# A change to a kernel

A Trainium2 kernel in Tile for eight cores. Each change is traced through the code before it is run; then its result is given, and at the end why.

## The inputs

From the reference program:

~~~python
kernel_name = 'mk_xattn_ffn_d1_seqx_r8_f5a9f1'
~~~

The reference program's inputs, by name, type and shape, before any split over the cores:

~~~text
x: bfloat16 [16, 256, 128]
ctx_1024: bfloat16 [16, 64, 128]
L0_xattn_Wk: bfloat16 [128, 128]
L0_xattn_Wv: bfloat16 [128, 128]
L0_xattn_bv: bfloat16 [128]
L0_xattn_Wq: bfloat16 [128, 128]
L0_xattn_bq: bfloat16 [128]
L0_xattn_Wo: bfloat16 [128, 128]
L0_xattn_bo: bfloat16 [128]
L0_ffn_Wr: bfloat16 [128, 8]
L0_ffn_br: bfloat16 [8]
L0_ffn_W1: bfloat16 [8, 128, 512]
L0_ffn_b1: bfloat16 [8, 512]
L0_ffn_g1: bfloat16 [8, 512]
L0_ffn_be1: bfloat16 [8, 512]
L0_ffn_W2: bfloat16 [8, 512, 128]
L0_ffn_b2: bfloat16 [8, 128]
L0_ffn_g2: bfloat16 [8, 128]
L0_ffn_be2: bfloat16 [8, 128]
~~~

## The kernel

This version passes the check below.

~~~python
import ml_dtypes
import numpy as np
from concourse import mybir
from concourse.libnrt import (
    PhysicalAddress,
    get_dma_mask_from_physical,
    logical_to_physical_core_id,
)
BF = mybir.dt.bfloat16
F16 = mybir.dt.float16
F32 = mybir.dt.float32
U32 = mybir.dt.uint32
AF = mybir.ActivationFunctionType
ALU = mybir.AluOpType
AX = mybir.AxisListType
ET = mybir.EngineType
EPS = 1e-5
CHIP = ("core_a", "core_b", "hbm")
def input_shard_spec():
    return {"x": (CHIP, None, None), "ctx_1024": (CHIP, None, None)}
def _route(arm, src_rank, dst_rank):
    base = arm.logical - arm.logical % 8
    s = logical_to_physical_core_id(base + src_rank, arm.node_id_4, trn_type="TRN2")
    d = logical_to_physical_core_id(base + dst_rank, arm.node_id_4, trn_type="TRN2")
    return PhysicalAddress.from_phys(d, node_id=arm.node_id_4), get_dma_mask_from_physical(s, d)
def kernel(tc, ins, outs):
    nc = tc.nc
    pe, act, dve, pool, sp = nc.tensor, nc.scalar, nc.vector, nc.gpsimd, nc.sync
    W = {k: ins["L0_ffn_" + k] for k in ("Wr", "br", "W1", "b1", "g1", "be1", "W2", "b2", "g2", "be2")}
    A = {k: ins["L0_xattn_" + k] for k in ("Wk", "Wv", "bv", "Wq", "bq", "Wo", "bo")}
    blob = np.zeros((128, 128 * 3 + 12 + 512), np.float32)
    eye = np.eye(128, dtype=np.float32)
    blob[:, 0:128] = eye
    blob[:, 128:256] = eye
    blob[127, 128:256] = -1.0
    blob[:, 255] = 0.0
    blob[0, 256 + 127] = 1.0
    for j in range(4):
        blob[j, 384 + j] = 1.0
        blob[j, 388 + j] = -1.0
        blob[4 + j, 388 + j] = 1.0
        blob[j, 396 + 128 * j:524 + 128 * j] = 1.0
    cdram = nc.inline_tensor(blob.astype(ml_dtypes.bfloat16), name="consts_bf")
    sb_cm = tc.sbuf_pool(name="sb", bufs=1)
    wk_cm = tc.sbuf_pool(name="wk", bufs=2)
    ps_cm = tc.psum_pool(name="ps", bufs=1)
    with sb_cm as sb, wk_cm as wk, ps_cm as ps:
        def T(shape, dt, name):
            return sb.tile(shape, dt, name=name)
        def PS(tag, shape, dt, name):
            return ps.tile(shape, dt, name=name, tag=tag, bufs={"z": 3, "h": 2, "a": 1, "s": 1, "m": 1}[tag])
        C = T([128, 908], BF, "C")
        IB = C[:, 0:128]
        X = T([128, 2, 2, 128], BF, "X")
        CTX = T([128, 128], BF, "CTX")
        WK, WQ, WV, WO = (T([128, 128], BF, n) for n in ("WK", "WQ", "WV", "WO"))
        W1 = T([128, 8, 512], BF, "W1")
        W2 = T([128, 8, 4, 128], BF, "W2")
        W1p = T([128, 8, 512], BF, "W1p")
        W2p = T([128, 8, 4, 128], BF, "W2p")
        GBR = T([16, 512], BF, "GBR")
        BQ = T([128, 2], BF, "BQ")
        BO = T([1, 128], BF, "BO")
        BR = T([1, 8], BF, "BR")
        WR = T([128, 8], BF, "WR")
        G2R = T([8, 128], BF, "G2R")
        FR = T([128, 2, 128], BF, "FR")
        B2R = T([8, 2, 128], BF, "B2R")
        ones = T([128, 128], BF, "ones")
        dve.memset(ones[:], 1.0)
        junk = T([128, 512], BF, "junk")
        dve.memset(junk[:], 0.0)
        IH = T([128, 128], F16, "IH")
        sp.dma_start(out=X[:], in_=ins["x"][:, :, :].rearrange("b (p a) d -> p b a d", a=2))
        act.dma_start(out=WQ[:], in_=A["Wq"][:, :])
        sp.dma_start(out=C[:, 0:396], in_=cdram[:, 0:396])
        act.dma_start(out=WK[:], in_=A["Wk"][:, :])
        act.preload_act_table_set("natural_log_exp_and_others")
        sp.dma_start(out=CTX[:], in_=ins["ctx_1024"][:, :, :].rearrange("b c d -> (b c) d"))
        sp.dma_start(out=WO[:], in_=A["Wo"][:, :])
        sp.dma_start(out=WV[:], in_=A["Wv"][:, :])
        pool.dma_start(out=BQ[:, 0:1], in_=A["bq"][:].rearrange("(p o) -> p o", o=1))
        pool.dma_start(out=BO[:], in_=A["bo"][:].rearrange("(o p) -> o p", o=1))
        pool.dma_start(out=BQ[:, 1:2], in_=A["bv"][:].rearrange("(p o) -> p o", o=1))
        pool.dma_start(out=GBR[0:8, :], in_=W["g1"][:, :])
        pool.dma_start(out=GBR[8:16, :], in_=W["be1"][:, :])
        pool.dma_start(out=W1p[127:128, :, :], in_=W["b1"][:, :].rearrange("(o e) f -> o e f", o=1))
        for e in range(0, 8, 2):
            sp.dma_start(out=W1[:, e:e + 2, :], in_=W["W1"][e:e + 2, :, :].rearrange("e d f -> d e f"))
            if e == 2:
                sp.dma_start(out=W2[:, 0:2], in_=W["W2"][0:2, :, :].rearrange("e (f c) d -> f e c d", c=4))
        for e in range(2, 8, 2):
            sp.dma_start(out=W2[:, e:e + 2], in_=W["W2"][e:e + 2, :, :].rearrange("e (f c) d -> f e c d", c=4))
        pool.dma_start(out=WR[:], in_=W["Wr"][:, :])
        pool.dma_start(out=BR[:], in_=W["br"][:].rearrange("(o p) -> o p", o=1))
        pool.memset(B2R[:], 0.0)
        pool.dma_start(out=C[:, 396:908], in_=cdram[:, 396:908])
        pool.memset(FR[:], 0.0)
        pool.dma_start(out=B2R[4:8], in_=W["b2"][:, :].rearrange("(g j) d -> j g d", g=2))
        pool.dma_start(out=G2R[:], in_=W["g2"][:, :])
        pool.dma_start(out=FR[4:8], in_=W["g2"][:, :].rearrange("(g j) d -> j g d", g=2))
        pool.dma_start(out=FR[8:12], in_=W["be2"][:, :].rearrange("(g j) d -> j g d", g=2))
        iota = T([128, 8], F32, "iota")
        pool.iota(iota[:], pattern=[[1, 8]], base=0, channel_multiplier=0, allow_small_or_imprecise_dtypes=True)
        eps1 = T([128, 1], F32, "eps1")
        dve.memset(eps1[:], EPS)
        xaT = T([128, 2, 256], F16, "xaT")
        dve.memset(xaT[:], 1.0)
        xnT = T([128, 4, 128], F16, "xnT")
        dve.memset(xnT[:], 1.0)
        VO = T([128, 2, 2, 128], F16, "VO")
        dve.memset(VO[:], 0.0)
        O512 = T([128, 32], BF, "O512")
        dve.memset(O512[:], 1.0 / 512)
        O128 = T([128, 32], BF, "O128")
        dve.memset(O128[:], 1.0 / 128)
        ONEH = T([1, 128], F16, "ONEH")
        dve.memset(ONEH[:], 1.0)
        jp = PS("z", [128, 512], F32, "jp")
        def warm(n, w=512, jp=jp):
            for _ in range(n):
                pe.matmul(jp[:, 0:w], lhsT=junk[:, 0:128], rhs=junk[:, 0:w], start=True, stop=True)
        XA = T([128, 4, 128], F16, "XA")
        XN = T([128, 4, 128], F16, "XN")
        st1 = T([128, 4, 6], F32, "st1")
        mv1 = T([128, 4, 2], F32, "mv1")
        lv1 = T([128, 4], F32, "lv1")
        rs1 = T([128, 4], F32, "rs1")
        P = T([128, 2, 2, 64], F16, "P")
        psm = T([128, 4], F32, "psm")
        nmx = T([128, 4], F32, "nmx")
        rinv = T([128, 4], F32, "rinv")
        PT = T([128, 2, 128], F16, "PT")
        X2 = T([128, 4, 128], F32, "X2")
        st2 = T([128, 4, 6], F32, "st2")
        mv2 = T([128, 4, 2], F32, "mv2")
        lv2s = T([128, 4], F32, "lv2s")
        rs2 = T([128, 4], F32, "rs2")
        def bn(b, src, st):
            for a in range(2):
                dve.bn_stats(st[:, 2 * b + a, :], src(2 * b + a))
        def ag(b, st, mv):
            for i in (2 * b, 2 * b + 1):
                dve.bn_aggr(mv[:, i, :], st[:, i, :])
        def rstd(b, mv, lv, rs):
            r = slice(2 * b, 2 * b + 2)
            act.activation(lv[:, r], mv[:, r, 1], AF.Ln, bias=eps1[:, 0:1])
            act.activation(rs[:, r], lv[:, r], AF.Exp, scale=-0.5)
        def norm(b, out, src, mv, rs):
            for i in (2 * b, 2 * b + 1):
                dve.tensor_scalar(out[:, i, :], src(i), mv[:, i, 0:1], rs[:, i:i + 1], op0=ALU.subtract, op1=ALU.mult)
        def turn(b, src, dst, tag="h"):
            tp = PS(tag, [128, 2, 128], F16, "tp")
            for a in range(2):
                pe.transpose(tp[:, a, :], src[:, 2 * b + a, :], IH[:])
            return lambda: act.copy(dst, tp[0:127, :, :])
        xs = lambda i: X[:, i // 2, i % 2, :]
        x2s = lambda i: X2[:, i, :]
        W1P = {}
        def prep_w1(e, tag="z"):
            w1_p = PS(tag, [128, 512], F32, "w1_p")
            pe.matmul(w1_p[:], lhsT=C[:, 128:256], rhs=W1[:, e, :], start=True, stop=True)
            return lambda eng=act.copy: eng(W1p[0:127, e, :], w1_p[0:127, :])
        GB = T([128, 8, 4, 2], BF, "GB")
        def prep_gb():
            gb_p = PS("m", [128, 4, 16], BF, "gb_p")
            for c in range(4):
                pe.transpose(gb_p[:, c, :], GBR[:, c::4], IB[0:16, 0:16])
            dve.tensor_copy(GB[:].rearrange("p e c s -> p c s e"), gb_p[:].rearrange("p c (s e) -> p c s e", s=2))
        def prep_w2(e):
            pool.tensor_tensor(W2p[:, e], W2[:, e], GB[:, e, :, 0:1].broadcast_to([128, 4, 128]), op=ALU.mult)
        CDB = T([128, 2, 4, 128], BF, "CDB")
        MSP = [T([128, 2, 128], BF, f"MSP{k}") for k in range(2)]
        MK = T([8, 4], F32, "MK")
        CDRP = {}
        CDc = T([128, 2, 2, 4], BF, "CDc")
        def rows_a(g):
            cd_p = PS("a", [128, 4, 2], F32, "cd_p")
            for j in range(4):
                for c in range(4):
                    pe.matmul(cd_p[:, j, :], lhsT=W2[:, 4 * g + j, c, :], rhs=GB[:, 4 * g + j, c, :], start=c == 0, stop=c == 3)
            act.copy(CDc[:, g].rearrange("p s j -> p j s"), cd_p[:])
        def rows_c():
            CDRP[0] = PS("a", [8, 2, 128], BF, "cdr_p")
            for g in range(2):
                pe.transpose(CDRP[0][:, g, :], CDc[:, g].rearrange("p s j -> p (s j)"), IB)
        CDR = T([8, 2, 128], BF, "CDR")
        def rows_d():
            dve.tensor_tensor(CDR[:], CDRP[0][:], B2R[:], op=ALU.add)
        def rows_e(j):
            dve.tensor_scalar(CDB[0:8, :, j, :], CDR[:], MK[:, j:j + 1], None, op0=ALU.mult)
        G2T = T([128, 8], F32, "G2T")
        DG = T([128, 8, 128], BF, "DG")
        def prep_g2t():
            g2_p = PS("s", [128, 8], BF, "g2_p")
            pe.transpose(g2_p[:], G2R[:], IB[0:8, 0:8])
            dve.tensor_copy(G2T[:], g2_p[:])
        def prep_dg(e):
            pool.tensor_scalar(DG[:, e, :], IB, G2T[:, e:e + 1], None, op0=ALU.mult)
        WRp = T([128, 8], F16, "WRp")
        def prep_wr():
            wr_p = PS("s", [128, 8], F32, "wr_p")
            pe.matmul(wr_p[:], lhsT=C[:, 128:256], rhs=WR[:], start=True, stop=False)
            pe.matmul(wr_p[:], lhsT=C[0:1, 256:384], rhs=BR[0:1, :], start=False, stop=True)
            dve.tensor_copy(WRp[:], wr_p[:])
        LG = T([128, 4, 8], F32, "LG")
        mx8 = T([128, 4, 8], F32, "mx8")
        ix8 = T([128, 4, 8], U32, "ix8")
        ixf = T([128, 4, 2], F32, "ixf")
        dl = T([128, 4], F32, "dl")
        ex = T([128, 4], F32, "ex")
        gk = T([128, 4, 2], F32, "gk")
        exq = T([128, 4], F32, "exq")
        geq = T([128, 4, 2, 8], F32, "geq")
        gate = T([128, 4, 8], F32, "gate")
        CM = T([128, 2, 2, 2, 128], BF, "CM")
        gte = T([128, 4, 2, 8], F32, "gte")
        def router(part):
            if part == 0:
                lg_p = PS("m", [128, 4, 8], F32, "lg_p")
                for i in range(4):
                    pe.matmul(lg_p[:, i, :], lhsT=xnT[:, i, :], rhs=WRp[:], start=True, stop=True)
                dve.tensor_copy(LG[:], lg_p[:])
            elif part == 1:
                for i in range(4):
                    dve.max(mx8[:, i, :], LG[:, i, :])
                for i in range(4):
                    dve.max_index(ix8[:, i, :], mx8[:, i, :], LG[:, i, :])
                dve.tensor_tensor(dl[:], mx8[:, :, 1], mx8[:, :, 0], op=ALU.subtract)
                dve.tensor_copy(ixf[:], ix8[:, :, 0:2])
            elif part == 2:
                act.activation(ex[:], dl[:], AF.Exp)
                dve.tensor_tensor(geq[:], iota[:].rearrange("p (a k e) -> p a k e", a=1, k=1).broadcast_to([128, 4, 2, 8]), ixf[:].rearrange("p a (k e) -> p a k e", e=1).broadcast_to([128, 4, 2, 8]), op=ALU.is_equal)
                dve.tensor_scalar(exq[:], ex[:], 1.0, None, op0=ALU.add)
            elif part == 3:
                dve.reciprocal(gk[:, :, 0], exq[:])
            elif part == 4:
                dve.tensor_tensor(gk[:, :, 1], gk[:, :, 0], ex[:], op=ALU.mult)
            elif part == 5:
                dve.tensor_tensor(gte[:], geq[:], gk[:].rearrange("p a (k e) -> p a k e", e=1).broadcast_to([128, 4, 2, 8]), op=ALU.mult)
            elif part == 6:
                dve.tensor_tensor(gate[:], gte[:, :, 0, :], gte[:, :, 1, :], op=ALU.add)
            else:
                for g in range(2):
                    dve.tensor_copy(CM[:, :, g, :, 8:12], gate[:, :, 4 * g:4 * g + 4].rearrange("p (b a) e -> p b a e", b=2))
        OUT = [T([128, 2, 128], BF, f"OUT{b}") for b in range(2)]
        RCV = [T([128, 7, 256], BF, f"RCV{b}") for b in range(2)]
        H, HQ, Z, ST, ACC, WW, WWQ, VEE, R1, R2, S2, MSB, PR, GC = ({} for _ in range(14))
        def mm1(i, hc):
            b, e = i // 8, i % 8
            xr = xnT[:, 2 * b:2 * b + 2, :].rearrange("p a t -> p (a t)")
            if hc == 0:
                H[i] = wk.tile([128, 4, 256], BF, name="H", bufs=4)
                HQ[i] = wk.tile([128, 4, 256], BF, name="HQ", bufs=4)
            hp = PS("h", [128, 2, 256], F32, "hp")
            for k in range(2):
                pe.matmul(hp[:, k, :], lhsT=W1p[:, e, 2 * hc + k::4], rhs=xr, start=True, stop=True)
            act.activation(H[i][:, 2 * hc:2 * hc + 2, :], hp[:], AF.Relu)
        def sq(i, hc):
            hs = slice(2 * hc, 2 * hc + 2)
            eng = pool if hc == 0 and 3 <= i < 15 else dve
            eng.tensor_tensor(HQ[i][:, hs, :], H[i][:, hs, :], H[i][:, hs, :], op=ALU.mult)
        HS, HQS = {}, {}
        def pair(i):
            HS[i] = wk.tile([128, 2, 256], BF, name="HS", bufs=3)
            dve.tensor_tensor(HS[i][:], H[i][:, 0:2, :], H[i][:, 2:4, :], op=ALU.add)
        def pairq(i):
            HQS[i] = wk.tile([128, 2, 256], BF, name="HQS", bufs=3)
            dve.tensor_tensor(HQS[i][:], HQ[i][:, 0:2, :], HQ[i][:, 2:4, :], op=ALU.add)
        def mm2(i):
            g, j, e = i // 4, i % 4, i % 8
            if j % 2 == 0:
                Z[g, j // 2] = PS("z", [128, 2, 256], F32, "zt")
            z = Z[g, j // 2]
            for c in range(4):
                pe.matmul(z[:, j % 2, :], lhsT=W2p[:, e, c, :], rhs=H[i][:, c, :], start=c == 0 and j % 2 == 0, stop=False)
        def stat(i):
            g, j = i // 4, i % 4
            if j == 0:
                ST[g] = PS("s", [128, 2, 2, 4, 32], F32, "st")
            n = 4 if i == 15 else 2
            for s, src in ((0, H[i] if i == 15 else HS[i]), (1, HQ[i] if i == 15 else HQS[i])):
                for t in range(2):
                    for c in range(n):
                        pe.matmul(ST[g][:, t, s, j, :], lhsT=src[:, c, 128 * t:128 * t + 128], rhs=O512[:], start=c == 0, stop=c == n - 1)
        def s1a(g):
            st = ST[g][:, :, :, :, 0]
            MSB[g] = MSP[g % 2]
            msq = wk.tile([128, 2, 4], F32, name="msq")
            ve = wk.tile([128, 2, 4], F32, name="ve")
            lv = wk.tile([128, 2, 4], F32, name="lv")
            VEE[g] = wk.tile([128, 2, 4], F32, name="vee")
            m = wk.tile([128, 2, 4], F32, name="m")
            dve.tensor_copy(m[:], st[:, :, 0, :])
            dve.tensor_tensor(msq[:], m[:], m[:], op=ALU.mult)
            dve.scalar_tensor_tensor(ve[:], st[:, :, 1, :], EPS, msq[:], op0=ALU.add, op1=ALU.subtract)
            dve.tensor_scalar(ve[:], ve[:], EPS, None, op0=ALU.max)
            S1[g] = m, ve, lv
        S1 = {}
        def s1c(g):
            m, ve, lv = S1[g]
            act.activation(lv[:], ve[:], AF.Ln)
            act.activation(MSB[g][:, :, 4:8], lv[:], AF.Exp, scale=0.5)
            dve.tensor_copy(MSB[g][:, :, 0:4], m[:])
            dve.tensor_scalar(VEE[g][:], ve[:], EPS, None, op0=ALU.mult)
        def s1b(g):
            r1_p = PS("m", [128, 2, 128], BF, "r1_p")
            for t in range(2):
                pe.transpose(r1_p[:, t, :], MSB[g][:, t, :], IB)
            R1[g] = wk.tile([128, 256], BF, name="R1")
            dve.tensor_copy(R1[g][:], r1_p[:].rearrange("p t d -> p (t d)"))
        def s2u(g, k):
            for j in (2 * k, 2 * k + 1):
                pe.matmul(Z[g, k][:, j % 2, :], lhsT=CDB[:, g % 2, j, :], rhs=R1[g][:], start=False, stop=j % 2 == 1)
        def s2a(g, k, e1=act, e2=dve):
            if k == 0:
                WW[g] = wk.tile([128, 4, 256], BF, name="WW")
                WWQ[g] = wk.tile([128, 4, 256], BF, name="WWQ")
            ks = slice(2 * k, 2 * k + 2)
            if e1 is act:
                act.activation(WW[g][:, ks, :], Z[g, k][:], AF.Relu)
            else:
                dve.tensor_scalar(WW[g][:, ks, :], Z[g, k][:], 0.0, None, op0=ALU.max)
            if e2 is act:
                act.activation(WWQ[g][:, ks, :], WW[g][:, ks, :], AF.Square)
            else:
                e2.tensor_tensor(WWQ[g][:, ks, :], WW[g][:, ks, :], WW[g][:, ks, :], op=ALU.mult)
        def s2b(g):
            S2[g] = PS("m", [128, 2, 2, 4, 32], F32, "s2")
            for j in range(4):
                for s, src in ((0, WW[g]), (1, WWQ[g])):
                    for t in range(2):
                        pe.matmul(S2[g][:, t, s, j, :], lhsT=src[:, j, 128 * t:128 * t + 128], rhs=O128[:], start=True, stop=True)
        LV2, MU2 = {}, {}
        def s2c(g):
            s2 = S2[g][:, :, :, :, 0]
            msq2 = wk.tile([128, 2, 4], F32, name="msq2")
            v2 = wk.tile([128, 2, 4], F32, name="v2")
            LV2[g] = wk.tile([128, 2, 4], F32, name="lv2")
            MU2[g] = wk.tile([128, 2, 4], F32, name="mu2")
            dve.tensor_copy(MU2[g][:], s2[:, :, 0, :])
            dve.tensor_tensor(msq2[:], MU2[g][:], MU2[g][:], op=ALU.mult)
            dve.tensor_tensor(v2[:], s2[:, :, 1, :], msq2[:], op=ALU.subtract)
            dve.scalar_tensor_tensor(v2[:], v2[:], 0.0, VEE[g][:], op0=ALU.max, op1=ALU.add)
            V2[g] = v2
        V2 = {}
        CMF = {g: T([128, 2, 4], F32, f"CMF{g}") for g in (2, 3)}
        def s2l(g):
            act.activation(LV2[g][:], V2[g][:], AF.Ln)
            act.activation(LV2[g][:], LV2[g][:], AF.Exp, scale=-0.5)
        def s2d(g):
            b, gg = g // 2, g % 2
            cm = CM[:, b, gg]
            gsl = gate[:, 2 * b:2 * b + 2, 4 * gg:4 * gg + 4]
            if g >= 2:
                dve.tensor_tensor(CMF[g][:], LV2[g][:], gsl, op=ALU.mult)
                dve.scalar_tensor_tensor(cm[:, :, 4:8], CMF[g][:], -1.0, MU2[g][:], op0=ALU.mult, op1=ALU.mult)
                return
            dve.tensor_tensor(cm[:, :, 0:4], LV2[g][:], gsl, op=ALU.mult)
            dve.scalar_tensor_tensor(cm[:, :, 4:8], cm[:, :, 0:4], -1.0, MU2[g][:], op0=ALU.mult, op1=ALU.mult)
        def s2e(g):
            r2_p = PS("m", [128, 2, 128], BF, "r2_p")
            for t in range(2):
                pe.transpose(r2_p[:, t, :], CM[:, g // 2, g % 2, t, :], IB)
            R2[g] = wk.tile([128, 256], BF, name="R2")
            dve.tensor_copy(R2[g][:], r2_p[:].rearrange("p t d -> p (t d)"))
        BCF = {}
        def s2f(g):
            BCF[g] = wk.tile([128, 4, 256], BF, name="BCF")
            row = tc.dram_tile([4, 256], BF, name=f"row{g}")
            sp.dma_start(out=row[:, :], in_=R2[g][0:4, :])
            sp.dma_start(out=BCF[g][:], in_=row[:, :].rearrange("(o j) t -> o j t", o=1).broadcast_to([128, 4, 256]))
        def s3d(g, k, eng=dve):
            if k == 0:
                PR[g] = wk.tile([128, 4, 256], BF, name="PR")
            ks = slice(2 * k, 2 * k + 2)
            eng.tensor_tensor(PR[g][:, ks, :], BCF[g][:, ks, :], WW[g][:, ks, :], op=ALU.mult)
        def s3b(g, k):
            gg, b = g % 2, g // 2
            if k == 0:
                if gg == 0:
                    ACC[b] = PS("a", [128, 2, 128], F32, "acc")
                for t in range(2):
                    pe.matmul(ACC[b][:, t, :], lhsT=R2[g][:, 128 * t:128 * t + 128], rhs=FR[:, gg, :], start=gg == 0 and t == 0, stop=False)
            for t in range(2):
                for j in (2 * k, 2 * k + 1):
                    pe.matmul(ACC[b][:, t, :], lhsT=PR[g][:, j, 128 * t:128 * t + 128], rhs=DG[:, 4 * gg + j, :], start=False, stop=gg == 1 and j == 3 and t == 1)
            if gg == 1 and k == 1:
                dve.tensor_tensor(OUT[b][:], ACC[b][:], X2[:, 2 * b:2 * b + 2, :], op=ALU.add)
        Y = {}
        def scaled_a(g, u):
            for j in range(4):
                for t in range(2):
                    pe.matmul(u[t][:, j, :], lhsT=WW[g][:, j, 128 * t:128 * t + 128], rhs=DG[:, 4 * (g % 2) + j, :], start=True, stop=True)
            Y[g] = T([128, 2, 4, 128], BF, f"Y{g}")
            return u
        def scaled_b(g, u):
            dve.tensor_tensor(Y[g][:, 0], u[0][:], CMF[g][:, 0, :].rearrange("p (j d) -> p j d", d=1).broadcast_to([128, 4, 128]), op=ALU.mult)
            for j in range(4):
                act.mul(Y[g][:, 1, j, :], u[1][:, j, :], CMF[g][:, 1, j:j + 1])
        def fold(g):
            if g == 2:
                ACC[1] = PS("a", [128, 2, 128], F32, "acc")
            for t in range(2):
                pe.matmul(ACC[1][:, t, :], lhsT=R2[g][:, 128 * t:128 * t + 128], rhs=FR[:, g % 2, :], start=g == 2 and t == 0, stop=False)
        def scaled_c(g):
            for j in range(4):
                for t in range(2):
                    pe.matmul(ACC[1][:, t, :], lhsT=IB, rhs=Y[g][:, t, j, :], start=False, stop=g == 3 and j == 3 and t == 1)
        def nmax(b, t_p):
            dve.tensor_reduce(nmx[:, 2 * b:2 * b + 2], t_p[:], axis=AX.X, op=ALU.max, negate=True)
        def expo(b, t_p):
            for a in range(2):
                i = 2 * b + a
                act.activation(P[:, b, a, :], t_p[:, a, :], AF.Exp, bias=nmx[:, i:i + 1], accum_out=psm[:, i:i + 1])
        def scores(b, tag):
            t_p = PS(tag, [128, 2, 64], F32, "t_p")
            for a in range(2):
                pe.matmul(t_p[:, a, :], lhsT=xaT[:, b, 128 * a:128 * a + 128], rhs=MQ[:, 64 * b:64 * b + 64], start=True, stop=True)
            return t_p
        def ptrans(b, tag="h"):
            pt_p = PS(tag, [128, 128], F16, "pt_p")
            pe.transpose(pt_p[:], P[:, b].rearrange("p a k -> p (a k)"), IH[:])
            dve.tensor_copy(PT[:, b, :], pt_p[:])
            dve.reciprocal(rinv[:, 2 * b:2 * b + 2], psm[:, 2 * b:2 * b + 2])
        def attend(b, tag="s"):
            o_p = PS(tag, [128, 2, 128], F32, "o_p")
            pe.matmul(o_p[:], lhsT=PT[:, b, :], rhs=VO[:, b], start=True, stop=True)
            for a in range(2):
                i = 2 * b + a
                dve.scalar_tensor_tensor(X2[:, i, :], o_p[:, a, :], rinv[:, i:i + 1], X[:, b, a, :], op0=ALU.mult, op1=ALU.add)
        with tc.manual_schedule(engines={ET.PE, ET.Activation, ET.DVE, ET.Pool}):
            warm(6)
            bn(0, xs, st1)
            ag(0, st1, mv1)
            rstd(0, mv1, lv1, rs1)
            WQC = T([128, 128], F16, "WQC")
            dve.tensor_tensor(WQC[:, 0:127], WQ[:, 0:127], WQ[:, 127:128].broadcast_to([128, 127]), op=ALU.subtract)
            dve.bn_stats(st1[:, 2, :], X[:, 1, 0, :])
            dve.tensor_copy(IH[:], IB)
            dve.tensor_copy(WQC[:, 127:128], BQ[:, 0:1])
            norm(0, XA, xs, mv1, rs1)
            gt_p = PS("m", [128, 128], F32, "gt_p")
            pe.matmul(gt_p[:], lhsT=WK[:], rhs=WQC[:], start=True, stop=True)
            cT_p = PS("a", [128, 128], BF, "cT_p")
            pe.transpose(cT_p[:], CTX[:], IB)
            wo_p = PS("s", [128, 128], BF, "wo_p")
            pe.transpose(wo_p[:], WO[:], IB)
            GT = T([128, 128], F16, "GT")
            act.mul(GT[:], gt_p[:], float(1.0 / np.sqrt(128.0)))
            cdup = T([128, 2, 2, 64], BF, "cdup")
            act.copy(cdup[:], cT_p[:].rearrange("p (b o k) -> p b o k", b=2, o=1).broadcast_to([128, 2, 2, 64]))
            woT = T([128, 128], BF, "woT")
            dve.tensor_copy(woT[:], wo_p[:])
            x0 = turn(0, XA, xaT[0:127, 0, :].rearrange("p (a t) -> p a t", a=2))
            x0()
            m_p = PS("m", [128, 128], F32, "m_p")
            pe.matmul(m_p[:], lhsT=GT[:], rhs=cdup[:, :, 0, :], start=True, stop=True)
            dve.bn_stats(st1[:, 3, :], X[:, 1, 1, :])
            MQ = T([128, 128], F16, "MQ")
            dve.tensor_copy(MQ[:], m_p[:])
            hv_p = PS("h", [128, 128], F32, "hv_p")
            pe.matmul(hv_p[:], lhsT=WV[:], rhs=woT[:], start=True, stop=True)
            HV = T([128, 128], F16, "HV")
            act.copy(HV[:], hv_p[:])
            ag(1, st1, mv1)
            t0 = scores(0, "s")
            nmax(0, t0)
            rstd(1, mv1, lv1, rs1)
            vo_p = PS("a", [128, 2, 128], F32, "vo_p")
            for b in range(2):
                pe.matmul(vo_p[:, b, :], lhsT=cdup[:, b].rearrange("p a k -> p (a k)"), rhs=HV[:], start=True, stop=False)
                pe.matmul(vo_p[:, b, :], lhsT=ones[0:1, :], rhs=BO[0:1, :], start=False, stop=False)
                pe.matmul(vo_p[:, b, :], lhsT=BQ[:, 1:2].broadcast_to([128, 128]), rhs=woT[:], start=False, stop=True)
            expo(0, t0)
            norm(1, XA, xs, mv1, rs1)
            act.copy(VO[0:64, :, 0, :], vo_p[0:64, :, :])
            act.copy(VO[64:128, :, 1, :], vo_p[64:128, :, :])
            ptrans(0)
            w0 = prep_w1(0)
            w0()
            attend(0)
            x1 = turn(1, XA, xaT[0:127, 1, :].rearrange("p (a t) -> p a t", a=2))
            x1()
            w1 = prep_w1(1)
            w1()
            bn(0, x2s, st2)
            ag(0, st2, mv2)
            rstd(0, mv2, lv2s, rs2)
            dve.tensor_copy(MK[:], C[0:8, 388:392])
            w2 = prep_w1(2)
            prep_gb()
            warm(1)
            w2()
            t1 = scores(1, "m")
            norm(0, XN, x2s, mv2, rs2)
            warm(1)
            nmax(1, t1)
            n0 = turn(0, XN, xnT[0:127, 0:2, :])
            n0()
            prep_w2(0)
            prep_w2(1)
            w3 = prep_w1(3, "a")
            def sqs(i):
                if i >= 1:
                    pairq(i - 1)
                sq(i, 0)
                if i < 15:
                    sq(i, 1)
                    pair(i)
                else:
                    sq(i, 1)
            for e in range(2, 8):
                prep_w2(e)
            w3(dve.tensor_copy)
            for z0 in (MSP[0], MSP[1], CDB, CM):
                dve.memset(z0[:], 0.0)
            for i in range(16):
                q, r = i // 4, i % 4
                if q >= 1 and r == 1:
                    s1a(q - 1)
                mm1(i, 0)
                mm1(i, 1)
                if i == 0:
                    expo(1, t1)
                    prep_wr()
                if i == 1:
                    prep_g2t()
                if i == 2:
                    attend(1, "m")
                if 1 <= i < 5:
                    prep_w1(3 + i, "a")(dve.tensor_copy if i < 2 else act.copy)
                if i == 2:
                    bn(1, x2s, st2)
                    ag(1, st2, mv2)
                    rstd(1, mv2, lv2s, rs2)
                if q >= 1 and r == 1:
                    s1c(q - 1)
                if q >= 2 and r == 0:
                    s2l(q - 2)
                if r != 2 or q == 0:
                    sqs(i)
                if i == 2:
                    norm(1, XN, x2s, mv2, rs2)
                if 3 <= i < 7:
                    prep_dg(2 * i - 6)
                    prep_dg(2 * i - 5)
                if q >= 2 and r == 0:
                    s2d(q - 2)
                if i == 12:
                    s3d(0, 0)
                    s3d(0, 1)
                if i >= 1:
                    mm2(i - 1)
                if q >= 2 and r == 1:
                    s2e(q - 2)
                    s2f(q - 2)
                if i == 13:
                    s3b(0, 0)
                if q >= 1 and r == 2:
                    s1b(q - 1)
                    sqs(i)
                if i == 3:
                    n1 = turn(1, XN, xnT[0:127, 2:4, :], "m")
                    n1()
                if i == 1:
                    ptrans(1, "m")
                if i == 5:
                    rows_c()
                    rows_d()
                if i >= 1:
                    stat(i - 1)
                if i == 13:
                    s3b(0, 1)
                if i == 4:
                    router(0)
                if i == 5:
                    for j in range(4):
                        rows_e(j)
                    router(1)
                if i == 6:
                    router(2)
                    router(3)
                if 2 <= i < 4:
                    rows_a(i - 2)
                if q >= 1 and r == 2:
                    s2u(q - 1, 0)
                    s2a(q - 1, 0)
                    s2u(q - 1, 1)
                    s2a(q - 1, 1)
                if i == 7:
                    for part in (4, 5, 6, 7):
                        router(part)
                if i == 15:
                    s3d(1, 0, pool)
                    s3d(1, 1, pool)
                if q >= 1 and r == 3:
                    s2b(q - 1)
                    s2c(q - 1)
            mm2(15)
            stat(15)
            uz = PS("z", [128, 4, 128], F32, "uz")
            jq = uz[:].rearrange("p j d -> p (j d)")
            s1a(3)
            s1c(3)
            s2l(2)
            s2d(2)
            u2 = scaled_a(2, [PS("h", [128, 4, 128], F32, "u_p") for t in range(2)])
            warm(2, 512, jq)
            s1b(3)
            s3b(1, 0)
            s3b(1, 1)
        o = outs[0][:, :, :].rearrange("(r b) (p a) d -> p r b (a d)", b=2, a=2)
        with tc.collective(replica_groups=[list(range(8))], shared_outs=[RCV[0][:], RCV[1][:]], sems=2) as cc:
            def send(arm, b):
                pa, mask = _route(arm, arm.logical % 8, 0)
                cc.remote_dma(RCV[b][:, arm.logical % 8 - 1], OUT[b][:].rearrange("p a d -> p (a d)"), remote_sem=cc.sems[b], pid=pa.pnc, routing_id=pa.rid, dma_engine_mask=mask)
            for arm in tc.SwitchCoreId([ET.Pool], n=256):
                if arm.logical % 8:
                    send(arm, 0)
                else:
                    cc.wait_entry_barrier(synchronizes=[RCV[0][:], RCV[1][:]])
            with tc.manual_schedule(engines={ET.PE, ET.Activation, ET.DVE, ET.Pool}):
                s2u(3, 0)
                s2u(3, 1)
                s2e(2)
                s2a(3, 0, act, act)
                s2a(3, 1, dve, dve)
                scaled_b(2, u2)
                u3 = scaled_a(3, [PS("s", [128, 4, 128], F32, "us"), uz])
                s2b(3)
                fold(2)
                scaled_c(2)
                jr = PS("h", [128, 512], F32, "jr")
                s2c(3)
                warm(2, 512, jr)
                s2l(3)
                s2d(3)
                s2e(3)
                scaled_b(3, u3)
                fold(3)
                scaled_c(3)
                dve.tensor_tensor(OUT[1][:], ACC[1][:], X2[:, 2:4, :], op=ALU.add)
            for arm in tc.SwitchCoreId([ET.Pool, ET.SP], n=256):
                if arm.logical % 8:
                    send(arm, 1)
                else:
                    total = sum(_route(arm, r, 0)[1].bit_count() for r in range(1, 8))
                    for b in range(2):
                        sp.dma_start(out=o[:, 0, b], in_=OUT[b][:].rearrange("p a d -> p (a d)"))
                        cc.wait_inc(cc.sems[b], total, acquire=[RCV[b][:]])
                        sp.dma_start(out=o[:, 1:8, b], in_=RCV[b][:])
~~~

## The check

Each version is built for the chip and then run in the instruction-level simulator with its race detector on. The run must end, and the outputs must be finite and agree with the reference within bounds. A version can fail by a data race, a semaphore race, a deadlock, NaN or inf, wrong values, a read of memory that it has not written, or a refusal by the build. The simulator fills memory that was never written with NaN and refuses most reads of bytes that still belong to an earlier tile. Tile gives a tile its slot at its first write; tiles of one tag take their slots in the order in which the code first writes them, while other ready work may be reordered; a deadlock over slots is found when the kernel is built. The race detector takes semaphore waits and drains, with what follows from them, as order. Queue order serves between TensorE's matmuls and transposes, except in the row-tile case below; on another engine it does not order a compute instruction's write after an earlier compute instruction's read, whatever the distance. It also counts as data races, when nothing orders them, two engines on one PSUM bank and 32-partition quadrant, reads included; two matmuls from different row tiles of one tiling mode into one bank and quadrant; and two Pool instructions in which different Q7 cores both read or both write the same 16 partitions, the cores being counted from each operand's start partition. A wait on an engine's compute instruction covers its earlier compute instructions. Most reads of SBUF or PSUM bytes last written under another tensor's name are refused, padding included.

## Change 1, to the kernel above

~~~diff
--- before.py
+++ after.py
@@ -278,8 +278,8 @@
             g, j = i // 4, i % 4
             if j == 0:
                 ST[g] = PS("s", [128, 2, 2, 4, 32], F32, "st")
-            n = 4 if i == 15 else 2
-            for s, src in ((0, H[i] if i == 15 else HS[i]), (1, HQ[i] if i == 15 else HQS[i])):
+            n = 2 if i in HS else 4
+            for s, src in ((0, HS.get(i, H[i])), (1, HQS.get(i, HQ[i]))):
                 for t in range(2):
                     for c in range(n):
                         pe.matmul(ST[g][:, t, s, j, :], lhsT=src[:, c, 128 * t:128 * t + 128], rhs=O512[:], start=c == 0, stop=c == n - 1)
@@ -501,15 +501,14 @@
             prep_w2(0)
             prep_w2(1)
             w3 = prep_w1(3, "a")
+            def paired(i):
+                return i >= 4 and i % 4 != 3
             def sqs(i):
-                if i >= 1:
+                if paired(i - 1):
+                    pair(i - 1)
                     pairq(i - 1)
                 sq(i, 0)
-                if i < 15:
-                    sq(i, 1)
-                    pair(i)
-                else:
-                    sq(i, 1)
+                sq(i, 1)
             for e in range(2, 8):
                 prep_w2(e)
             w3(dve.tensor_copy)
@@ -568,7 +567,9 @@
                 if i == 5:
                     rows_c()
                     rows_d()
-                if i >= 1:
+                if paired(i - 2):
+                    stat(i - 2)
+                if i >= 1 and not paired(i - 1):
                     stat(i - 1)
                 if i == 13:
                     s3b(0, 1)
~~~

### Trace

1. The diff, hunk by hunk.
- `stat`: `n = 2 if i in HS else 4`, with sources `HS.get(i, H[i])` and `HQS.get(i, HQ[i])`. It touches the reads of the H, HQ, HS and HQS tiles (wk pool) and the matmuls into `ST[g]`, PSUM tag "s" with one slot.
- `sqs`: a new `paired(i)`, true for i >= 4 with i % 4 != 3. `pair` moves from tile i in `sqs(i)` to tile i-1, beside `pairq(i-1)`, and both run only where paired. `sq(i, 0)` and `sq(i, 1)` always run.
- Main loop: `stat(i - 2)` if `paired(i - 2)`, then `stat(i - 1)` if i >= 1 and `paired(i - 1)` is false.
- The tail after the loop, `mm2(15)`, `stat(15)`, `s1a(3)`, is not in any hunk.

2. The set of paired indices. From `i >= 4 and i % 4 != 3`: 4, 5, 6, 8, 9, 10, 12, 13, 14. Unpaired: 0, 1, 2, 3, 7, 11, 15. `paired(-1)` and `paired(-2)` are false because of `i >= 4`, and the second stat line has its own `i >= 1`, so the first trips index nothing negative.

3. Source choice in `stat`. Are the dictionary lookups sound? `HS.get(i, H[i])` evaluates `H[i]` always, and `H[i]` is set by `mm1(i, 0)`, so no missing key arises. Membership in HS is decided when the Python line runs. `pair(4)` runs inside `sqs(5)`; `stat(4)` is called at i=6, when 4 is in HS. `stat(3)` is called at i=4 with 3 absent, so n=4 and the source is H[3], shape [128, 4, 256]; c reaches 3, in range. For i=4, n=2 and HS is [128, 2, 256]; c reaches 1, in range. `pairq` runs with `pair`, so HS and HQS agree. Both forms sum the four chunks against `O512`, so the means are the same apart from rounding. bf16 lhsT against bf16 rhs is the operand pair that `stat(15)` already used. Closed by `pair(i - 1)` and `pairq(i - 1)` standing together.

4. Does each `pair` come before its `stat`? `sqs(i)` runs early in the trip, unless r is 2 and q >= 1, when it follows `s1b(q - 1)`, still ahead of the stat lines. Trip 6: `sqs(6)` calls pair(5), pairq(5); then `stat(4)`, whose HS[4] came from trip 5. Trip 8: `sqs(8)` has `paired(7)` false, so no pair; `stat(6)` uses HS[6] from `sqs(7)`. Trip 10: `stat(8)` uses HS[8] from `sqs(9)`. For unpaired tiles, trip 1: `sq(0, ·)` ran in trip 0, ahead of `stat(0)`. Data is written before it is read in code order, and Tile generates the semaphores between VectorE, Pool and TensorE. This closes.

5. Slots of the wk rings. H and HQ have four buffers each; could a longer life cause a cycle? H[4] is last read by `mm2(4)` and `pair(4)`, both in trip 5, and H[8] takes its slot in trip 8. H[3] is read by `stat(3)` in trip 4; H[7] is written in trip 7. HQ[7] is read by `stat(7)` in trip 8; HQ[11] first written in trip 11. HQ[4] ends with `pairq(4)` in trip 5. HS has three buffers: HS[4] (trip 5) is read in trip 6, HS[5] (trip 6) in trip 7, HS[6] (trip 7) in trip 8; the fourth, HS[8], is written in trip 9, after `stat(4)` in trip 6. No write waits on a reader that follows it in any queue. No deadlock there.

6. The stat calls, counted by trip.
- i=1: stat(0); i=2: stat(1); i=3: stat(2); i=4: stat(3).
- i=5: `paired(3)` false, `paired(4)` true, so none.
- i=6: stat(4); i=7: stat(5); i=8: stat(6), then stat(7).
- i=9: none; i=10: stat(8); i=11: stat(9); i=12: stat(10), stat(11).
- i=13: none; i=14: stat(12); i=15: `paired(13)` gives stat(13); `paired(14)` is true, so the second line is skipped.
- After the loop: stat(15).

Where is `stat(14)`? Its place is the first new line at i=16, but the loop is `for i in range(16)`. The second line excluded it at i=15. The tail prints only `stat(15)`. So `stat(14)` is never issued. In the code before the change, `stat(i - 1)` at i=15 issued it.

7. What does the missing call leave out? Tile 14 is g=3, j=2. `ST[3]` is allocated at j=0, in `stat(12)`, shape [128, 2, 2, 4, 32] F32: 512 words per partition, one bank. Stats 12, 13 and 15 write j = 0, 1 and 3. The 32-column slices `ST[3][:, t, s, 2, :]` for t and s in {0, 1} get no write: four slices, 128 words per partition. Does any other matmul cover them? Each write names exactly `ST[g][:, t, s, j, :]`, so no. A matmul with `start` clears has_written bits over the bank, but the Trainium skill's PSUM page states that the data is not changed; nothing fills the hole.

8. Who reads it? `s1a(3)` in the tail: `st = ST[g][:, :, :, :, 0]`, then `dve.tensor_copy(m[:], st[:, :, 0, :])`, which takes all four j, j=2 included; also `st[:, :, 1, :]` in the `scalar_tensor_tensor`. Those bytes were last written under `ST[2]`, the previous tile of tag "s" (one slot: `"s": 1`), by `stat(10)` at trip 12. The check refuses most reads of bytes still belonging to an earlier tile. HS[14] and HQS[14] are made in `sqs(15)` and never read, which confirms that the call is missing rather than moved.

9. Is anything earlier broken? `s1a(0)` at i=5 follows stats 0..3 at trips 1..4. `s1a(1)` at i=9 follows stats 4..7 (trips 6, 7, 8, 8). `s1a(2)` at i=13 follows stats 8..11 (trips 10, 11, 12, 12). ST[1] is first written at i=6, after `s1a(0)` has read ST[0] at i=5; ST[2] at i=10, after i=9; ST[3] at i=14, after i=13. The other early users of "s" in the loop, `wr_p` at i=0 and `g2_p` at i=1, precede `stat(0)` in the code. The single slot never waits on a later reader. Groups 0 to 2 are therefore complete, and no earlier race or cycle shows.

10. Weighing. One fault is certain on every schedule: `stat(14)` is never called, and `s1a(3)` reads the j=2 columns of `ST[3]`, which that tile never had written. It is met as a refused read, before wrong values or NaN could reach an output. The forecast is a read of memory still holding another tile's data.

Verdict before the run: it reads memory that it has not written, or goes out of bounds (chance of passing: 2 in 100).

### Result

The version read memory that it had not written, or went out of bounds.

~~~text
concourse.bass_interp.WorkerFailure: Worker process crashed during simulation: 1 (exit code 1), 2 (exit code 1), 3 (exit code 1), 4 (exit code 1), 5 (exit code 1), 6 (exit code 1), 7 (exit code 1), 8 (exit code 1)
Worker 1 raised RuntimeError: Attempt to read data for psum tensor st_1053 (id: 81) accessed memory that's potentially conflicting with
- st_854 (line 51, id: 66)
(The other workers' errors are in this exception's `raised`, and on stderr.)
~~~

## Trying a fix

Steps 6 to 8 found this fault. In Worker 1's message, st_1053 (id 81) is likely `ST[3]`, read by `s1a(3)`; st_854 (line 51, id 66) is likely `ST[2]`. The repair has to supply the missing `stat(14)` between `sqs(15)` and `s1a(3)`.

~~~diff
--- before.py
+++ after.py
@@ -600,4 +600,5 @@
                     s2c(q - 1)
             mm2(15)
+            stat(14)
             stat(15)
             uz = PS("z", [128, 4, 128], F32, "uz")
~~~

The tail now writes the four j=2 slices of `ST[3]` before `s1a(3)` reads the tile, from `HS[14]` and `HQS[14]`, which `sqs(15)` makes. That is 8 matmuls, each sum of two finished before the next starts. `ST[3]` exists since `stat(12)`, so no slot is added, and the three buffers of HS and HQS suffice. All 16 tiles are then counted once. The remaining risk is a fault that the crash hid; none shows in the loop. Chance of passing: 94 in 100.

The patched version passed the check.

The patched version passed in the simulator; it was not run on a chip. Both `stat` lines of the loop stay as the change left them, and `stat(14)` sums the two chunks of `HS[14]` and `HQS[14]`. The patch cures the fault and gives up no part of the change. The same call could stand in the loop at i=15, after `sqs(15)`.

## Why change 1 failed

The check's rule decides: most reads of bytes last written under another tensor's name are refused, this VectorE read included. Before the change, `stat(i - 1)` at i=15 served tile 14 and the tail served tile 15, so all four j of `ST[3]` were written before `s1a(3)`. The message does not name the reading instruction; `s1a(3)` follows from the code.

On a chip (not run) the read would return what the bank holds, and expert 6 of the second batch would be normalised with another tile's mean and variance: PSUM data stays until overwritten, by the Trainium skill's PSUM page.

The trace in hindsight. The forecast before the run was right. Step 6 decided it by counting the calls trip by trip, and steps 7 and 8 carried the gap to the single "s" slot and to `s1a(3)`. The result settles that the gap shows as a refused read in the simulator. The patched version bears out, in the simulator, the closings of steps 3, 4, 5 and 9 on sources, order and slots, since it keeps every line of the change. No second fault showed.

To carry over. When a change delays a loop's per-tile call by one trip, count the calls through the last trip and the tail: a tile whose call moved past the loop's end leaves its slice of a shared PSUM tile unwritten.
